# A change to a kernel

A Trainium2 kernel in raw Bass. Each change is traced through the code before it is run; then its result is given, and at the end why.

## The inputs

The reference program's inputs, by name, type and shape:

~~~text
r_dense_features: float32 [512, 128]
ids: int32 [512, 26]
tbl_0: float32 [125000, 128]
tbl_1: float32 [1250, 128]
tbl_2: float32 [1000, 128]
tbl_3: float32 [12500, 128]
tbl_4: float32 [1000, 128]
tbl_5: float32 [12500, 128]
tbl_6: float32 [1250, 128]
tbl_7: float32 [1000, 128]
tbl_8: float32 [1250, 128]
tbl_9: float32 [1000, 128]
tbl_10: float32 [1000, 128]
tbl_11: float32 [12500, 128]
tbl_12: float32 [1000, 128]
tbl_13: float32 [1000, 128]
tbl_14: float32 [12500, 128]
tbl_15: float32 [1000, 128]
tbl_16: float32 [1250, 128]
tbl_17: float32 [12500, 128]
tbl_18: float32 [1250, 128]
tbl_19: float32 [12500, 128]
tbl_20: float32 [1250, 128]
tbl_21: float32 [1000, 128]
tbl_22: float32 [1000, 128]
tbl_23: float32 [1000, 128]
tbl_24: float32 [1250, 128]
tbl_25: float32 [1000, 128]
W_top1: float32 [607, 512]
b_top1: float32 [512]
W_top2: float32 [512, 256]
b_top2: float32 [256]
W_top3: float32 [256, 1]
~~~

## The kernel

This version passes the check below.

~~~python
from contextlib import ExitStack
import concourse.bass as bass
import numpy as np
from concourse import mybir
F32 = mybir.dt.float32
F32R = mybir.dt.float32r
I32 = mybir.dt.int32
U32 = mybir.dt.uint32
ALU = mybir.AluOpType
ACT = mybir.ActivationFunctionType
P = 128
BATCH = 512
TILES = BATCH // P
DIM = 128
NUM_TABLES = 26
NODES = NUM_TABLES + 1
SLOTS = 32
QUAD = 32
TABLE_ROWS = [125000, 1250, 1000, 12500, 1000, 12500, 1250, 1000, 1250, 1000, 1000, 12500, 1000,
              1000, 12500, 1000, 1250, 12500, 1250, 12500, 1250, 1000, 1000, 1000, 1250, 1000]
FULL_CHUNKS = 8
ACT_CHUNK = FULL_CHUNKS - 1
LONG_CHUNKS = 2
NUM_PICKED = 14
PAIRS = NUM_PICKED // 2
SHORT_ROWS = P * FULL_CHUNKS
BY_ROWS = sorted((f for f, rows in enumerate(TABLE_ROWS) if rows <= P * (FULL_CHUNKS + LONG_CHUNKS)),
                 key=lambda f: TABLE_ROWS[f])[:NUM_PICKED]
LONG = [f for f in BY_ROWS if TABLE_ROWS[f] > SHORT_ROWS]
PICKED = LONG + [f for f in BY_ROWS if f not in LONG]
PASSES = []
for pair in range(PAIRS):
    if 2 * pair < len(LONG):
        PASSES.append((pair, SHORT_ROWS, LONG_CHUNKS, True, False))
        PASSES.append((pair, 0, FULL_CHUNKS, False, True))
    else:
        PASSES.append((pair, 0, FULL_CHUNKS, True, True))
NP = len(PASSES)
CHUNKS_OF = [n for _, _, n, _, _ in PASSES]
DVE_CHUNKS = [min(n, ACT_CHUNK) for n in CHUNKS_OF]
ACT_CHUNKS = [n - d for n, d in zip(CHUNKS_OF, DVE_CHUNKS)]
CHUNKS_BEFORE = [sum(CHUNKS_OF[:p]) for p in range(NP + 1)]
DVE_BEFORE = [sum(DVE_CHUNKS[:p]) for p in range(NP + 1)]
ACT_BEFORE = [sum(ACT_CHUNKS[:p]) for p in range(NP + 1)]
LAST_PASS = [max(p for p in range(NP) if PASSES[p][0] == pair) for pair in range(PAIRS)]
FIRST_PASS = [min(p for p in range(NP) if PASSES[p][0] == pair) for pair in range(PAIRS)]
LO_PIECE = 8
GATHERED = [f for f in range(NUM_TABLES) if f not in PICKED]
NODE_AT = [0] + [1 + f for f in PICKED + GATHERED]
FIRST_GATHERED = 1 + NUM_PICKED
IDS_RING = 2
PASS_RING = 3
TABLE_RING = 2 * PASS_RING
GROUPS = [[range(0, 4), range(4, 8), range(8, 12)] if t < TILES - 1 else
          [range(0, 4), range(4, 8), range(8, 10), range(10, 12)] for t in range(TILES)]
FIRST_GROUP = [sum(len(GROUPS[u]) for u in range(t)) for t in range(TILES)]
GROUP_AT = [(t, g) for t in range(TILES) for g in range(len(GROUPS[t]))]
GATHER_RING = 3
PICK_TURNS = {NP - 3: [(0, 0)], NP - 2: [(0, 1)], NP - 1: [(0, 2), (1, 0)]}
DENSE_PASS = 2
FREE_GATHERS = 20
GATHERS_A_PASS = 5
LATE_GATHER = 41
BREATH = 256
PAUSES = {41: 1, 45: 2}
LANDED = {0: 41, 2: 45}
LO_AFTER = [[0], [1], [2, 3]] + [[p + 1] for p in range(3, NP - 1)] + [[]]
def raw_slot(p):
    return 2 * ((p - NP) % PASS_RING)
ORDER = [[0, 1] if n == LONG_CHUNKS else [2, 3, 4, 5, 6, 7, 0, 1] for n in CHUNKS_OF]
def last_use(p, c):
    for q in range(p - 1, -1, -1):
        if c < CHUNKS_OF[q]:
            return CHUNKS_BEFORE[q] + ORDER[q].index(c) + 1
    return None
IN_COLUMNS = np.arange(P).reshape(2, 2, QUAD).transpose(0, 2, 1).reshape(P)
REPEATS = [0, 1, 9]
SLOT_NODE = list(range(NODES)) + REPEATS
LAYERS = [[(30, 23), (30, 19), (30, 5), (28, 1)],
          [(8, 2), (10, 7), (15, 11), (19, 15)]]
CHUNKS = 4
BIAS_QUAD, BIAS_ROW = 3, P - 1
H1, H2 = 512, 256
K1, K2 = H1 // P, H2 // P
H1_ACT = 3
PARTS = [(0, QUAD // 2), (QUAD // 2, QUAD)]
def pair_rows():
    held = {}
    for quads in LAYERS:
        for q, (rows, c0) in enumerate(quads):
            for k in range(CHUNKS):
                for r in range(rows):
                    held[QUAD * q + r, k] = (SLOT_NODE[r], c0 + k)
    at = {}
    for place, (i, c) in held.items():
        if i != c:
            at[min(i, c), max(i, c)] = place
    assert len(at) == NODES * (NODES - 1) // 2
    out = []
    for (i, c), (part, chunk) in at.items():
        a, b = sorted((NODE_AT[i], NODE_AT[c]))
        out.append((part, chunk, DIM + a * NODES - a * (a + 1) // 2 + (b - a - 1)))
    return out
def mover(t, g):
    return ["scalar", "scalar", "vector"][g] if t == 0 else ["scalar", "vector"][g % 2]
def group_number(t, g):
    return FIRST_GROUP[t] + g
def group_bank(t, g):
    return (1 + group_number(t, g)) % 2
def moved_count(engine, tile, group):
    return sum(mover(t, g) == engine for t, g in GROUP_AT if (t, g) <= (tile, group))
def pieces_of(t):
    return PARTS if t == 0 else [(0, QUAD)]
def pieces_before(t):
    return sum(len(pieces_of(u)) for u in range(t))
def build(nc, dense, ids, ids_picked, picked_tables, tables, w1, w2, last_weights, out):
    with ExitStack() as ctx:
        def sb(name, shape, dt=F32):
            return ctx.enter_context(nc.sbuf_tensor(name, shape, dt))
        def psum(name, shape):
            return ctx.enter_context(nc.psum_tensor(name, shape, F32))
        def sem(name):
            return ctx.enter_context(nc.semaphore(name))
        ids_sb = sb("ids_sb", [P, TILES, len(GATHERED)], I32)
        ids_row = sb("ids_row", [P, IDS_RING, 2, BATCH], I32)
        dense_sb = sb("dense_sb", [P, TILES, DIM])
        w2_sb = sb("w2_sb", [P, K1, H2])
        last_sb = sb("last_sb", [P, 2, K2])
        w3_sb, b2_sb = last_sb[:, 0], last_sb[:, 1]
        identity = sb("identity", [P, P])
        row_number = {0: sb("row_number", [P, FULL_CHUNKS]), SHORT_ROWS: sb("row_number_long", [P, LONG_CHUNKS])}
        minus_row = sb("minus_row", [P, FULL_CHUNKS])
        distance = sb("distance", [P, 2, BATCH])
        table_raw = sb("table_raw", [P, TABLE_RING, FULL_CHUNKS, DIM])
        table_hi = sb("table_hi", [P, 2, 2, FULL_CHUNKS, DIM], F32R)
        table_lo = sb("table_lo", [P, 2, 2, FULL_CHUNKS, DIM], F32R)
        onehot = sb("onehot", [P, FULL_CHUNKS, 2, BATCH], F32R)
        w1_slots = table_raw[:, 0:3].rearrange("p s c d -> p (s c d)")
        w1_sb = w1_slots.rearrange("p (c o) -> p c o", o=H1)
        breath = sb("breath", [P, BREATH])
        rows = sb("rows", [P, GATHER_RING, len(GATHERED), DIM])
        dense_t = sb("dense_t", [DIM, BATCH])
        cols = sb("cols", [DIM, BATCH, SLOTS])
        z = sb("z", [P, 2, CHUNKS, P])
        h1 = sb("h1", [P, 2, K1, P])
        h2 = sb("h2", [P, 2, K2, P])
        y_sb = sb("y_sb", [1, BATCH])
        dots_ps = psum("dots_ps", [P, QUAD, 2, SLOTS])
        acc_ps = [psum("acc_ps0", [P, 512]), psum("acc_ps1", [P, 512])]
        turn_ps = [psum("turn_ps0", [P, 4, P]), psum("turn_ps1", [P, 4, P])]
        spare = [dots_ps[:, 8 * i:8 * (i + 1)].rearrange("p b e c -> p (b e c)") for i in range(2)]
        def picked_ps(pair):
            return [acc_ps[0][:], acc_ps[1][:]] if (PAIRS - 1 - pair) % 2 == 0 else spare
        def h1_ps(o):
            return acc_ps[0][:, o * P:(o + 1) * P] if o < H1_ACT else acc_ps[1][:, 0:P]
        def h2_ps(t, o):
            if t >= TILES - 2:
                return turn_ps[o][:, 0, :]
            return acc_ps[0][:, 3 * P:4 * P] if o == 0 else acc_ps[1][:, P:2 * P]
        def y_ps(t):
            return turn_ps[1][0:1, 1, :] if t >= TILES - 2 else acc_ps[1][0:1, 2 * P:3 * P]
        ids_in = sem("ids_in")
        breathed = sem("breathed")
        ids_row_in = [sem(f"ids_row_in{i}") for i in range(IDS_RING)]
        dense_in = sem("dense_in")
        w1_in = sem("w1_in")
        w2_in = sem("w2_in")
        small_in = sem("small_in")
        table_in = [sem(f"table_in{i}") for i in range(TABLE_RING)]
        rows_in = [[sem(f"rows_in{t}_{g}") for g in range(len(GROUPS[t]))] for t in range(TILES)]
        ones_ready = sem("ones_ready")
        identity_ready = sem("identity_ready")
        numbers_ready = sem("numbers_ready")
        cleared = sem("cleared")
        hi_ready = sem("hi_ready")
        lo_ready = sem("lo_ready")
        onehot_ready = {"scalar": sem("onehot_ready_act"), "vector": sem("onehot_ready_dve")}
        distance_ready = sem("distance_ready")
        hi_used = sem("hi_used")
        chunk_done = sem("chunk_done")
        last_done = sem("last_done")
        picked_moved = sem("picked_moved")
        first_moved = sem("first_moved")
        rest_moved = sem("rest_moved")
        dense_turned = sem("dense_turned")
        dense_moved = sem("dense_moved")
        turned = sem("turned")
        turned_moved = {"scalar": sem("turned_moved_act"), "vector": sem("turned_moved_dve")}
        dots_done = sem("dots_done")
        under_moved = {"scalar": sem("under_moved_act"), "vector": sem("under_moved_dve")}
        z_ready = {"scalar": sem("z_ready_act"), "vector": sem("z_ready_dve")}
        w1_folded = sem("w1_folded")
        layer1_done = sem("layer1_done")
        h1_ready = {"scalar": sem("h1_ready_act"), "vector": sem("h1_ready_dve")}
        layer2_done = sem("layer2_done")
        h2_ready = {"scalar": sem("h2_ready_act"), "vector": sem("h2_ready_dve")}
        layer3_done = sem("layer3_done")
        y_moved = sem("y_moved")
        out_done = sem("out_done")
        block = ctx.enter_context(nc.Block())
        @block.sync
        def _(sp):
            def load_ids_row(pair):
                src = ids_picked[pair:pair + 1].to_broadcast([P, 2, BATCH])
                sp.dma_start(ids_row[:, pair % IDS_RING], src).then_inc(ids_row_in[pair % IDS_RING], 16)
            def load_tables(p):
                n = CHUNKS_OF[p]
                for i in range(2):
                    slot = raw_slot(p) + i
                    r0 = 2 * P * CHUNKS_BEFORE[p] + i * P * n
                    src = picked_tables[r0:r0 + P * n].rearrange("(p c) d -> p c d", c=n)
                    sp.dma_start(table_raw[:, slot, 0:n], src).then_inc(table_in[slot], 16)
            load_ids_row(0)
            load_tables(0)
            load_tables(1)
            load_ids_row(1)
            load_tables(2)
            sp.dma_start(dense_sb[:], dense).then_inc(dense_in, 16)
            sp.dma_start(w2_sb[:], w2).then_inc(w2_in, 16)
            sp.dma_start(last_sb[:], last_weights).then_inc(small_in, 16)
            for pair in range(IDS_RING, PAIRS):
                p = FIRST_PASS[pair]
                if p >= PASS_RING:
                    sp.wait_ge(lo_ready, p - PASS_RING + 1)
                    load_tables(p)
                last = LAST_PASS[pair - IDS_RING]
                sp.wait_ge(onehot_ready["vector"], DVE_BEFORE[last + 1])
                sp.wait_ge(onehot_ready["scalar"], ACT_BEFORE[last + 1])
                load_ids_row(pair)
            sp.wait_ge(lo_ready, NP - 1)
            sp.dma_start(w1_sb, w1).then_inc(w1_in, 16)
            sp.wait_ge(y_moved, TILES)
            sp.dma_start(out.rearrange("(o b) c -> o (b c)", o=1), y_sb[:]).then_inc(out_done, 16)
            sp.wait_ge(out_done, 16)
        @block.gpsimd
        def _(pool):
            nc.gpsimd.iota(row_number[0][:], pattern=[[1, FULL_CHUNKS]], base=0, channel_multiplier=FULL_CHUNKS,
                           allow_small_or_imprecise_dtypes=True).then_inc(numbers_ready, 1)
            nc.gpsimd.iota(row_number[SHORT_ROWS][:], pattern=[[1, LONG_CHUNKS]], base=SHORT_ROWS,
                           channel_multiplier=LONG_CHUNKS,
                           allow_small_or_imprecise_dtypes=True).then_inc(numbers_ready, 1)
            nc.gpsimd.iota(minus_row[:], pattern=[[-1, FULL_CHUNKS]], base=0, channel_multiplier=-FULL_CHUNKS,
                           allow_small_or_imprecise_dtypes=True).then_inc(numbers_ready, 1)
            nc.gpsimd.memset(identity[:], 1.0).then_inc(ones_ready, 1)
            pool.wait_ge(ones_ready, 1)
            nc.gpsimd.affine_select(out=identity[:], in_=identity[:], compare_op=ALU.is_equal, fill=0.0,
                                    base=0, pattern=[[-1, P]],
                                    channel_multiplier=1).then_inc(identity_ready, 1)
            pool.wait_ge(ids_in, 16)
            for t in range(TILES):
                for g, group in enumerate(GROUPS[t]):
                    for n in group:
                        k = t * len(GATHERED) + n
                        if t >= GATHER_RING:
                            old = [g0 for g0, group0 in enumerate(GROUPS[t - GATHER_RING]) if n in group0][0]
                            pool.wait_ge(turned, group_number(t - GATHER_RING, old) + 1)
                        if k in PAUSES:
                            pool.wait_ge(dots_done, 2 * (PAUSES[k] + 1))
                        if k >= FREE_GATHERS and (k - FREE_GATHERS) % GATHERS_A_PASS == 0:
                            pool.wait_ge(hi_used, min(4 + (k - FREE_GATHERS) // GATHERS_A_PASS, NP))
                        if k >= LATE_GATHER:
                            if k > LATE_GATHER:
                                pool.wait_ge(breathed, k - LATE_GATHER)
                            nc.gpsimd.memset(breath[:], 0.0).then_inc(breathed, 1)
                        index = bass.IndirectOffsetOnAxis(ap=ids_sb[:, t, n:n + 1].bitcast(U32), axis=0)
                        nc.gpsimd.indirect_dma_start(rows[:, t % GATHER_RING, n, :], None,
                                                     tables[GATHERED[n]][:, :], index).then_inc(rows_in[t][g], 16)
        def move_turned(engine, wait_ge, copy, t, g):
            if mover(t, g) != engine:
                return
            wait_ge(turned, group_number(t, g) + 1)
            n0, n1 = FIRST_GATHERED + GROUPS[t][g][0], FIRST_GATHERED + GROUPS[t][g][-1] + 1
            bank = turn_ps[group_bank(t, g)]
            copy(cols[:, t * P:(t + 1) * P, n0:n1].rearrange("d b n -> d n b"),
                 bank[:, 0:n1 - n0, :]).then_inc(turned_moved[engine], 1)
        def move_columns(copy, t, s, samples, layer):
            b0, b1 = samples
            for q, (rows_of, c0) in enumerate(LAYERS[layer]):
                src = dots_ps[QUAD * s:QUAD * s + rows_of, b0:b1, s % 2, c0 - 1:c0 - 1 + CHUNKS]
                last = copy(z[QUAD * q:QUAD * q + rows_of, t % 2, :, QUAD * s + b0:QUAD * s + b1],
                            src.rearrange("i b c -> i c b"))
            return last
        def move_under(engine, wait_ge, copy, t, i, s):
            wait_ge(dots_done, 2 * t + (i + 1 if len(pieces_of(t)) == 2 else 2))
            if t >= 2:
                wait_ge(layer1_done, 2 * (t - 1))
            if t == 0:
                wait_ge(cleared, 2)
            move_columns(copy, t, s, pieces_of(t)[i], 0).then_inc(under_moved[engine], 1)
        def move_over(engine, wait_ge, copy, t, i, s):
            wait_ge(under_moved[engine], 2 * (pieces_before(t) + i) + s // 2 + 1)
            move_columns(copy, t, s, pieces_of(t)[i], 1).then_inc(z_ready[engine], 1)
        @block.scalar
        def _(act):
            act.dma_start(ids_sb[:], ids).then_inc(ids_in, 16)
            def copy(dst, src):
                return nc.scalar.activation(dst, src, ACT.Copy)
            def split_hi(p):
                n = CHUNKS_OF[p]
                if p >= 2:
                    act.wait_ge(hi_used, p - 1)
                    act.wait_ge(lo_ready, p - 1)
                for i in range(2):
                    slot = raw_slot(p) + i
                    act.wait_ge(table_in[slot], 16 * (p // PASS_RING + 1))
                    copy(table_hi[:, p % 2, i, 0:n], table_raw[:, slot, 0:n]).then_inc(hi_ready, 1)
            def measure(p):
                pair = PASSES[p][0]
                act.wait_ge(ids_row_in[pair % IDS_RING], 16 * (pair // IDS_RING + 1))
                if ACT_BEFORE[p] == 0:
                    act.wait_ge(numbers_ready, 3)
                else:
                    act.wait_ge(onehot_ready["scalar"], ACT_BEFORE[p])
                nc.scalar.activation(distance[:], ids_row[:, pair % IDS_RING], ACT.Abs,
                                     bias=minus_row[:, ACT_CHUNK:ACT_CHUNK + 1]).then_inc(distance_ready, 1)
            def finish_onehot(p):
                used = last_use(p, ACT_CHUNK)
                if used:
                    act.wait_ge(chunk_done, used)
                act.wait_ge(distance_ready, ACT_BEFORE[p + 1])
                nc.scalar.activation(onehot[:, ACT_CHUNK], distance[:], ACT.Relu, bias=1.0,
                                     scale=-1.0).then_inc(onehot_ready["scalar"], 1)
            def move_picked(pair):
                act.wait_ge(chunk_done, CHUNKS_BEFORE[LAST_PASS[pair] + 1])
                for i in range(2):
                    place = 1 + 2 * pair + i
                    src = picked_ps(pair)[i]
                    if place in REPEATS:
                        copy(cols[:, :, NODES + REPEATS.index(place)], src)
                    copy(cols[:, :, place], src).then_inc(picked_moved, 1)
            def move_group(t, g):
                move_turned("scalar", act.wait_ge, copy, t, g)
            def move_dense(part):
                turned_ps = turn_ps[0][:].rearrange("d t b -> d (t b)")
                if part == 0:
                    act.wait_ge(dense_turned, 1)
                    copy(dense_t[:].rearrange("d (h e j) -> d h e j", e=2, j=QUAD),
                         turned_ps.rearrange("d (h j e) -> d h e j", e=2, j=QUAD)).then_inc(dense_moved, 1)
                else:
                    slot = 0 if part == 1 else NODES + REPEATS.index(0)
                    copy(cols[:, :, slot], turned_ps).then_inc(dense_moved, 1)
            split_hi(0)
            measure(1)
            finish_onehot(1)
            split_hi(1)
            for p in range(1, NP):
                if p >= 2:
                    measure(p)
                if p + 1 < NP:
                    split_hi(p + 1)
                if p >= 2:
                    finish_onehot(p)
                for t, g in PICK_TURNS.get(p - 1, ()):
                    move_group(t, g)
                if PASSES[p - 1][4]:
                    move_picked(PASSES[p - 1][0])
                if p - DENSE_PASS in (1, 2, 3):
                    move_dense(p - DENSE_PASS - 1)
            for t, g in PICK_TURNS.get(NP - 1, ()):
                move_group(t, g)
            act.wait_ge(last_done, 1)
            copy(cols[:, 0:P, NUM_PICKED - 1], picked_ps(PAIRS - 1)[0][:, 0:P]).then_inc(first_moved, 1)
            copy(cols[:, P:BATCH, NUM_PICKED - 1], picked_ps(PAIRS - 1)[0][:, P:BATCH]).then_inc(rest_moved, 1)
            for g in range(len(GROUPS[1])):
                if (1, g) not in PICK_TURNS[NP - 1]:
                    move_group(1, g)
            act.wait_ge(small_in, 16)
            def evacuate(t, i, s):
                move_under("scalar", act.wait_ge, copy, t, i, s)
                move_over("scalar", act.wait_ge, copy, t, i, s)
            def activate1(t):
                act.wait_ge(layer1_done, 2 * t + 1)
                if t >= 2:
                    act.wait_ge(layer2_done, 2 * (t - 1))
                nc.scalar.activation(h1[:, t % 2, 0:H1_ACT, :].rearrange("p k b -> p (k b)"),
                                     acc_ps[0][:, 0:H1_ACT * P], ACT.Relu).then_inc(h1_ready["scalar"], 1)
            def activate2(t):
                act.wait_ge(layer2_done, 2 * t + 1)
                if t >= 2:
                    act.wait_ge(layer3_done, t - 1)
                nc.scalar.activation(h2[:, t % 2, 0, :], h2_ps(t, 0), ACT.Relu,
                                     bias=b2_sb[:, 0:1]).then_inc(h2_ready["scalar"], 1)
            for i in range(2):
                evacuate(0, i, 0)
                evacuate(0, i, 2)
            move_group(2, 0)
            move_group(2, 2)
            for t in range(TILES):
                if t + 1 < TILES:
                    evacuate(t + 1, 0, 0)
                activate1(t)
                if t + 1 < TILES:
                    evacuate(t + 1, 0, 2)
                activate2(t)
                if t == 0:
                    move_group(3, 0)
                if t == 1:
                    move_group(3, 2)
        @block.vector
        def _(dve):
            copy = nc.vector.tensor_copy
            nc.vector.memset(z[0:QUAD * BIAS_QUAD], 0.0)
            nc.vector.memset(z[QUAD * BIAS_QUAD:P], 1.0).then_inc(cleared, 1)
            nc.vector.memset(cols[:, :, len(SLOT_NODE):SLOTS], 0.0).then_inc(cleared, 1)
            def make_onehot(p):
                pair, first_row = PASSES[p][0:2]
                dve.wait_ge(ids_row_in[pair % IDS_RING], 16 * (pair // IDS_RING + 1))
                for c in ORDER[p]:
                    if c == ACT_CHUNK:
                        continue
                    used = last_use(p, c)
                    if used:
                        dve.wait_ge(chunk_done, used)
                    nc.vector.tensor_scalar(onehot[:, c], ids_row[:, pair % IDS_RING],
                                            row_number[first_row][:, c:c + 1], None,
                                            ALU.is_equal).then_inc(onehot_ready["vector"], 1)
            def split_lo(p):
                n = CHUNKS_OF[p]
                slot = raw_slot(p)
                dve.wait_ge(hi_ready, 2 * p + 2)
                if p >= 2:
                    dve.wait_ge(chunk_done, CHUNKS_BEFORE[p - 1])
                for i in range(2):
                    for c0 in range(0, n, LO_PIECE):
                        part = slice(c0, min(c0 + LO_PIECE, n))
                        last = nc.vector.tensor_tensor(table_lo[:, p % 2, i, part], table_raw[:, slot + i, part],
                                                       table_hi[:, p % 2, i, part], ALU.subtract)
                last.then_inc(lo_ready, 1)
            def move_group(t, g):
                move_turned("vector", dve.wait_ge, copy, t, g)
            dve.wait_ge(numbers_ready, 3)
            for p in range(NP):
                make_onehot(p)
                for q in LO_AFTER[p]:
                    split_lo(q)
                for t, g in PICK_TURNS.get(p, ()):
                    move_group(t, g)
            dve.wait_ge(w1_in, 16)
            nc.vector.tensor_tensor(w1_sb[:, CHUNKS], w1_sb[:, CHUNKS], w1_sb[:, CHUNKS + 1],
                                    ALU.add).then_inc(w1_folded, 1)
            dve.wait_ge(last_done, 2)
            copy(cols[:, 0:P, NUM_PICKED], picked_ps(PAIRS - 1)[1][:, 0:P]).then_inc(first_moved, 1)
            for g in range(len(GROUPS[1])):
                if (1, g) not in PICK_TURNS[NP - 1]:
                    move_group(1, g)
            copy(cols[:, P:BATCH, NUM_PICKED], picked_ps(PAIRS - 1)[1][:, P:BATCH]).then_inc(rest_moved, 1)
            dve.wait_ge(small_in, 16)
            def under(t, i, s):
                move_under("vector", dve.wait_ge, copy, t, i, s)
            def over(t, i, s):
                move_over("vector", dve.wait_ge, copy, t, i, s)
            def activate1(t):
                dve.wait_ge(layer1_done, 2 * t + 2)
                if t >= 2:
                    dve.wait_ge(layer2_done, 2 * (t - 1))
                nc.vector.tensor_scalar(h1[:, t % 2, H1_ACT, :], h1_ps(H1_ACT), 0.0, None,
                                        ALU.max).then_inc(h1_ready["vector"], 1)
            def activate2(t):
                dve.wait_ge(layer2_done, 2 * t + 2)
                if t >= 2:
                    dve.wait_ge(layer3_done, t - 1)
                nc.vector.tensor_scalar(h2[:, t % 2, 1, :], h2_ps(t, 1), b2_sb[:, 1:2], 0.0,
                                        ALU.add, ALU.max).then_inc(h2_ready["vector"], 1)
            def move_y(t):
                dve.wait_ge(layer3_done, t + 1)
                copy(y_sb[:, t * P:(t + 1) * P], y_ps(t)).then_inc(y_moved, 1)
            for i in range(2):
                for s in (1, 3):
                    under(0, i, s)
                    over(0, i, s)
            move_group(2, 1)
            for t in range(TILES):
                if t >= 1:
                    move_y(t - 1)
                if t == 1:
                    move_group(3, 1)
                if t + 1 < TILES:
                    under(t + 1, 0, 1)
                    over(t + 1, 0, 1)
                    under(t + 1, 0, 3)
                activate1(t)
                if t + 1 < TILES:
                    over(t + 1, 0, 3)
                activate2(t)
                if t == 1:
                    move_group(3, 3)
            move_y(TILES - 1)
        @block.tensor
        def _(pe):
            def pick(p):
                pair, _, n, first, last_one = PASSES[p]
                sums = picked_ps(pair)
                pe.wait_ge(hi_ready, 2 * p + 2)
                if first and pair >= 2:
                    pe.wait_ge(picked_moved, 2 * (pair - 1))
                made_by_dve = [c for c in ORDER[p] if c != ACT_CHUNK]
                for c in ORDER[p]:
                    if c == ACT_CHUNK:
                        pe.wait_ge(onehot_ready["scalar"], ACT_BEFORE[p + 1])
                    else:
                        pe.wait_ge(onehot_ready["vector"], DVE_BEFORE[p] + made_by_dve.index(c) + 1)
                    for i in range(2):
                        last = nc.tensor.matmul(sums[i], table_hi[:, p % 2, i, c, :], onehot[:, c, i, :],
                                                start=first and c == ORDER[p][0], stop=False)
                last.then_inc(hi_used, 1)
                if p == DENSE_PASS:
                    turn_dense()
                for t, g in PICK_TURNS.get(p, ()):
                    turn(t, g)
                pe.wait_ge(lo_ready, p + 1)
                def low(i, c):
                    return nc.tensor.matmul(sums[i], table_lo[:, p % 2, i, c, :],
                                            onehot[:, c, i, :], start=False, stop=last_one and c == ORDER[p][-1])
                if p < NP - 1:
                    for c in ORDER[p]:
                        low(0, c)
                        low(1, c).then_inc(chunk_done, 1)
                else:
                    for i in range(2):
                        for c in ORDER[p]:
                            last = low(i, c)
                        last.then_inc(last_done, 1)
            def turn_dense():
                pe.wait_ge(dense_in, 16)
                for t in range(TILES):
                    last = nc.tensor.transpose(turn_ps[0][:, t, :], dense_sb[:, t, :], identity[:])
                last.then_inc(dense_turned, 1)
            def turn(t, g):
                m = group_number(t, g)
                pe.wait_ge(rows_in[t][g], 16 * len(GROUPS[t][g]))
                if m == 1:
                    pe.wait_ge(dense_moved, 3)
                if m >= 2:
                    engine = mover(*GROUP_AT[m - 2])
                    pe.wait_ge(turned_moved[engine], moved_count(engine, *GROUP_AT[m - 2]))
                for i, n in enumerate(GROUPS[t][g]):
                    last = nc.tensor.transpose(turn_ps[group_bank(t, g)][:, i, :], rows[:, t % GATHER_RING, n, :],
                                               identity[:])
                last.then_inc(turned, 1)
            def landed(count):
                for t, g in GROUP_AT:
                    first = t * len(GATHERED) + GROUPS[t][g][0]
                    if count - 8 < first < count:
                        pe.wait_ge(rows_in[t][g], 16 * min(len(GROUPS[t][g]), count - first))
            def dots(t, between=None):
                if t == 0:
                    pe.wait_ge(dense_moved, 3)
                    pe.wait_ge(picked_moved, NUM_PICKED - 2)
                    pe.wait_ge(first_moved, 2)
                    pe.wait_ge(cleared, 2)
                if t in LANDED:
                    landed(LANDED[t])
                if t == 1:
                    pe.wait_ge(rest_moved, 2)
                for engine in ("scalar", "vector"):
                    pe.wait_ge(turned_moved[engine], moved_count(engine, t, len(GROUPS[t]) - 1))
                for i, (b0, b1) in enumerate(PARTS):
                    for engine in ("scalar", "vector"):
                        if t == 1:
                            pe.wait_ge(z_ready[engine], 2 * (i + 1))
                        if t >= 2:
                            pe.wait_ge(z_ready[engine], 2 * pieces_before(t))
                    for b in range(b0, b1):
                        for g in range(2):
                            first = t * P + 2 * QUAD * g + 2 * b
                            two = cols[:, first:first + 2, :]
                            last = nc.tensor.matmul(dots_ps[2 * QUAD * g:2 * QUAD * (g + 1), b, :, 0:NODES - 1],
                                                    two.rearrange("d b n -> d (b n)"), two[:, :, 1:NODES],
                                                    start=True, stop=True)
                    last.then_inc(dots_done, 1)
                    if i == 0 and between:
                        between()
            def layer1_dense(t):
                if t == 0:
                    pe.wait_ge(w1_folded, 1)
                    pe.wait_ge(rest_moved, 2)
                for o in range(K1):
                    if t >= 1 and o == 0:
                        pe.wait_ge(h1_ready["scalar"], t)
                        pe.wait_ge(h2_ready["scalar"], min(t, TILES - 2))
                    if t >= 1 and o == H1_ACT:
                        pe.wait_ge(h1_ready["vector"], t)
                        pe.wait_ge(y_moved, min(t, TILES - 2))
                    nc.tensor.matmul(h1_ps(o), w1_sb[:, CHUNKS, o * P:(o + 1) * P],
                                     dense_t[:, t * P:(t + 1) * P], start=o in (0, H1_ACT), stop=False,
                                     skip_group_check=True)
            def layer1(t, blocks):
                pe.wait_ge(z_ready["scalar"], 2 * pieces_before(t + 1))
                pe.wait_ge(z_ready["vector"], 2 * pieces_before(t + 1))
                for o in blocks:
                    for c in range(CHUNKS):
                        last = nc.tensor.matmul(h1_ps(o), w1_sb[:, c, o * P:(o + 1) * P], z[:, t % 2, c, :],
                                                start=False, stop=(c == CHUNKS - 1), skip_group_check=True)
                last.then_inc(layer1_done, 1)
            def layer2(t):
                if t == 0:
                    pe.wait_ge(w2_in, 16)
                if t >= 1:
                    pe.wait_ge(y_moved, t)
                pe.wait_ge(h1_ready["scalar"], t + 1)
                for o in range(K2):
                    for k in range(K1):
                        if o == 0 and k == H1_ACT:
                            pe.wait_ge(h1_ready["vector"], t + 1)
                        last = nc.tensor.matmul(h2_ps(t, o), w2_sb[:, k, o * P:(o + 1) * P],
                                                h1[:, t % 2, k, :], start=(k == 0), stop=(k == K1 - 1))
                    last.then_inc(layer2_done, 1)
            def layer3(t):
                if t == 0:
                    pe.wait_ge(small_in, 16)
                pe.wait_ge(h2_ready["scalar"], t + 1)
                pe.wait_ge(h2_ready["vector"], t + 1)
                for k in range(K2):
                    last = nc.tensor.matmul(y_ps(t), w3_sb[:, k:k + 1], h2[:, t % 2, k, :],
                                            start=(k == 0), stop=(k == K2 - 1))
                last.then_inc(layer3_done, 1)
            pe.wait_ge(identity_ready, 1)
            for p in range(NP):
                pick(p)
            for g in range(len(GROUPS[1])):
                if (1, g) not in PICK_TURNS[NP - 1]:
                    turn(1, g)
            dots(0)
            layer1_dense(0)
            turn(2, 0)
            turn(2, 1)
            dots(1)
            turn(2, 2)
            for t in range(TILES):
                if t >= 1:
                    layer1_dense(t)
                if t + 1 == TILES:
                    layer3(t - 1)
                layer1(t, range(H1_ACT))
                layer1(t, (H1_ACT,))
                layer2(t)
                if t == 0:
                    def between():
                        layer3(0)
                        turn(3, 0)
                        turn(3, 1)
                    dots(2, between)
                if t == 1:
                    turn(3, 2)
                    turn(3, 3)
                    dots(3, lambda: layer3(1))
            layer3(TILES - 1)
def kernel(**inputs):
    import concourse.bacc as bacc
    from concourse.bass_utils import run_bass_kernel_spmd
    nc = bacc.Bacc("TRN2", target_bir_lowering=False, num_devices=1)
    arrays = {}
    def declare(name, a):
        a = np.ascontiguousarray(a)
        arrays[name] = a
        return nc.dram_tensor(name, a.shape, mybir.dt.from_np(a.dtype), kind="ExternalInput").ap()
    w = np.asarray(inputs["W_top1"])
    w1 = np.zeros((P, CHUNKS + 2, H1), w.dtype)
    part, chunk, row = np.array(pair_rows()).T
    w1[part, chunk] = w[row]
    w1[BIAS_ROW, 0] = inputs["b_top1"]
    w1[:, CHUNKS] = w[:DIM]
    w1[:, CHUNKS + 1] = w[-DIM:]
    order = (np.arange(TILES)[:, None] * P + IN_COLUMNS).reshape(BATCH)
    ids = np.asarray(inputs["ids"])[order]
    padded = np.zeros((2 * P * CHUNKS_BEFORE[NP], DIM), w.dtype)
    for p, (pair, first_row, n, _, _) in enumerate(PASSES):
        for i in range(2):
            part = np.asarray(inputs[f"tbl_{PICKED[2 * pair + i]}"])[first_row:first_row + P * n]
            r0 = 2 * P * CHUNKS_BEFORE[p] + i * P * n
            padded[r0:r0 + len(part)] = part
    out = nc.dram_tensor("out_y", (BATCH, 1), F32, kind="ExternalOutput").ap()
    build(nc,
          declare("dense", np.asarray(inputs["r_dense_features"])[order].reshape(TILES, P, DIM).transpose(1, 0, 2)),
          declare("ids", ids[:, GATHERED].reshape(TILES, P, len(GATHERED)).transpose(1, 0, 2)),
          declare("ids_picked", ids[:, PICKED].T.reshape(PAIRS, 2, BATCH)),
          declare("picked_tables", padded),
          {f: declare(f"tbl_{f}", inputs[f"tbl_{f}"]) for f in GATHERED},
          declare("w1", w1),
          declare("w2", np.asarray(inputs["W_top2"]).reshape(K1, P, H2).transpose(1, 0, 2)),
          declare("last_weights", np.stack([np.asarray(inputs["W_top3"]).reshape(K2, P).T,
                                            np.asarray(inputs["b_top2"]).reshape(K2, P).T], axis=1)),
          out)
    result = run_bass_kernel_spmd(nc, [arrays], core_ids=[0])
    return result.results[0]["out_y"]
~~~

## The check

Each version is built for the chip and then run in the instruction-level simulator with its race detector on. The run must end, and the outputs must be finite and agree with the reference within bounds. A version can fail by a data race, a semaphore race, a deadlock, NaN or inf, wrong values, a read of memory that it has not written, or a refusal by the build. The simulator fills memory that was never written with NaN and refuses most reads of bytes that still belong to an earlier tile.

## Change 1, to the kernel above

~~~diff
--- before.py
+++ after.py
@@ -577,10 +577,8 @@
                 for o in range(K1):
                     if t >= 1 and o == 0:
                         pe.wait_ge(h1_ready["scalar"], t)
-                        pe.wait_ge(h2_ready["scalar"], min(t, TILES - 2))
                     if t >= 1 and o == H1_ACT:
                         pe.wait_ge(h1_ready["vector"], t)
-                        pe.wait_ge(y_moved, min(t, TILES - 2))
                     nc.tensor.matmul(h1_ps(o), w1_sb[:, CHUNKS, o * P:(o + 1) * P],
                                      dense_t[:, t * P:(t + 1) * P], start=o in (0, H1_ACT), stop=False,
                                      skip_group_check=True)
@@ -595,7 +593,7 @@
             def layer2(t):
                 if t == 0:
                     pe.wait_ge(w2_in, 16)
-                if t >= 1:
+                if t == TILES - 1:
                     pe.wait_ge(y_moved, t)
                 pe.wait_ge(h1_ready["scalar"], t + 1)
                 for o in range(K2):
@@ -603,16 +601,19 @@
                         if o == 0 and k == H1_ACT:
                             pe.wait_ge(h1_ready["vector"], t + 1)
                         last = nc.tensor.matmul(h2_ps(t, o), w2_sb[:, k, o * P:(o + 1) * P],
-                                                h1[:, t % 2, k, :], start=(k == 0), stop=(k == K1 - 1))
+                                                h1[:, t % 2, k, :], start=(t >= TILES - 2 and k == 0),
+                                                stop=(k == K1 - 1), skip_group_check=True)
                     last.then_inc(layer2_done, 1)
             def layer3(t):
                 if t == 0:
                     pe.wait_ge(small_in, 16)
-                pe.wait_ge(h2_ready["scalar"], t + 1)
-                pe.wait_ge(h2_ready["vector"], t + 1)
-                for k in range(K2):
+                if 1 <= t < TILES - 2:
+                    pe.wait_ge(y_moved, t)
+                for k, engine in enumerate(("scalar", "vector")):
+                    pe.wait_ge(h2_ready[engine], t + 1)
                     last = nc.tensor.matmul(y_ps(t), w3_sb[:, k:k + 1], h2[:, t % 2, k, :],
-                                            start=(k == 0), stop=(k == K2 - 1))
+                                            start=(t >= TILES - 2 and k == 0), stop=(k == K2 - 1),
+                                            skip_group_check=True)
                 last.then_inc(layer3_done, 1)
             pe.wait_ge(identity_ready, 1)
             for p in range(NP):
@@ -626,25 +627,31 @@
             turn(2, 1)
             dots(1)
             turn(2, 2)
-            for t in range(TILES):
-                if t >= 1:
-                    layer1_dense(t)
-                if t + 1 == TILES:
-                    layer3(t - 1)
-                layer1(t, range(H1_ACT))
-                layer1(t, (H1_ACT,))
-                layer2(t)
-                if t == 0:
-                    def between():
-                        layer3(0)
-                        turn(3, 0)
-                        turn(3, 1)
-                    dots(2, between)
-                if t == 1:
-                    turn(3, 2)
-                    turn(3, 3)
-                    dots(3, lambda: layer3(1))
-            layer3(TILES - 1)
+            layer1(0, range(H1_ACT))
+            layer1(0, (H1_ACT,))
+            layer2(0)
+            layer1_dense(1)
+            def between():
+                layer3(0)
+                turn(3, 0)
+                turn(3, 1)
+            dots(2, between)
+            layer1(1, range(H1_ACT))
+            layer1(1, (H1_ACT,))
+            layer2(1)
+            turn(3, 2)
+            turn(3, 3)
+            layer1_dense(2)
+            dots(3, lambda: layer3(1))
+            layer1(2, range(H1_ACT))
+            layer1(2, (H1_ACT,))
+            layer2(2)
+            layer1_dense(3)
+            layer3(2)
+            layer1(3, range(H1_ACT))
+            layer1(3, (H1_ACT,))
+            layer2(3)
+            layer3(3)
 def kernel(**inputs):
     import concourse.bacc as bacc
     from concourse.bass_utils import run_bass_kernel_spmd
~~~

### Trace

1. The diff, hunk by hunk.
- `layer1_dense`: drops the waits on `h2_ready["scalar"]` and `y_moved` before writes to `acc_ps[0]` and `acc_ps[1]`.
- `layer2`: the `y_moved` wait remains only for t=3; `start` is now true only for t>=2, and `skip_group_check` is added.
- `layer3`: adds `y_moved >= t` for t=1; the two `h2_ready` waits move to one per k; `start` is true only for t>=2.
- Main sequence: unrolled. `layer1_dense(1)` now precedes `dots(2)`/`layer3(0)` and `layer1_dense(2)` precedes `dots(3)`/`layer3(1)`; `layer1_dense(3)` precedes `layer3(2)`, as before.

2. PSUM layout. Each `acc_ps` tensor is [128, 512] fp32, which is 2 KiB per partition or one bank. `acc_ps[0]` holds h1 blocks 0..2 in columns 0-383 and `h2_ps(t,0)` in 384-511 for t<2. `acc_ps[1]` holds h1 block 3 in 0-127, `h2_ps(t,1)` in 128-255 and y in row 0, 256-383, for t<2. For t>=2, h2 and y live in `turn_ps`.

3. Do the cleared `start` flags leave stale sums in h2? `layer1_dense(0)` has `start=o in (0, H1_ACT)`, and its M=128 output clears the bits of both full banks in all four quadrants. `layer2(0)` at k=0 therefore finds clear bits in its columns and overwrites, and k=1..3 add. `layer1_dense(1)` clears them again before `layer2(1)`. `layer2(2)` and `layer2(3)` start normally in `turn_ps`. The h2 values are right.

4. And y? `layer3(0)` runs after `layer1_dense(1)`, which cleared `acc_ps[1]`; its k=0 overwrites and k=1 adds. `layer1_dense(2)` clears again before `layer3(1)`. A `start` in `layer3(0)` would have cleared the dense partial's bits in quadrant 0 of h1 block 3, so false is the flag this order needs. `layer3(2)` and `layer3(3)` start in `turn_ps[1]`, after h2 there is complete. No wrong accumulation arises.

5. Are the bytes of h1, h2 and y protected against overwriting? `layer1_dense(1)` waits `h1_ready["scalar"] >= 1` and, at o=3, `h1_ready["vector"] >= 1`, so h1(0) has been read. `layer2(1)` waits `h1_ready["scalar"] >= 2`; on the scalar queue `activate2(0)` precedes `activate1(1)`, and ScalarE is strict FIFO. Block o=1 follows the vector wait of 2, with the same order on VectorE. `layer3(1)` waits `y_moved >= 1`, and `layer2(3)` waits 3 before `layer3(3)` reuses `y_ps`. Byte for byte, reuse is ordered.

6. Can the new order deadlock? `layer1_dense(1)` needs `activate1(0)`. On ScalarE that comes after `evacuate(1,0,0)`, which needs `dots(1)`, issued earlier. `activate2(0)` needs only `layer2(0)`. `move_y(0)` needs `layer3(0)`, inside `dots(2)`, whose z waits of 2*3=6 come from tile 1. `layer1_dense(2)` needs h1_ready of 2; VectorE first does `move_y(0)`, `move_group(3,1)` and most of tile 2's moves, all fed by `dots(2)`, and then `activate1(1)`. `turn(3,3)` needs group (3,1) moved, which precedes that activation. At the end, `layer2(3)` wants `y_moved` 3; `move_y(2)` follows `layer3(2)`, issued earlier. There is no cycle.

7. Does `layer1_dense(1)` meet a reader in the same bank? Tensor queue: `layer2(0)` block o=0 increments `layer2_done` to 1, block o=1 increments it to 2, then `layer1_dense(1)` o=0 waits only for `h1_ready["scalar"] >= 1`. That count was already required by `layer2(0)`, so it holds nothing back. ScalarE, after `act.wait_ge(layer2_done, 2 * t + 1)` with value 1, runs `nc.scalar.activation(h2[:, t % 2, 0, :], h2_ps(t, 0), ACT.Relu, ...)`, reading columns 384-511 of `acc_ps[0]` on 128 partitions. TensorE meanwhile may write columns 0-383 of that bank, all four quadrants.

8. Does anything else order that pair? The activation increments `h2_ready["scalar"]` to 1. The removed line waited for it; its next waiter is `layer3(0)`, now issued after `layer1_dense(1)`, inside `dots(2, between)`. In the reverse direction, ScalarE's read waits on nothing that `layer1_dense(1)` increments. So neither happens before the other. The Trainium skill's PSUM page states that a TensorE write and a ScalarE read in one bank × quadrant collide even at disjoint columns, with an error and wrong reads; disjoint columns are no protection.

9. The vector side of the same call. At o=3 the wait is `h1_ready["vector"] >= 1`, already required inside `layer2(0)`. VectorE's `activate2(0)` reads columns 128-255 of `acc_ps[1]` after `layer2_done >= 2`, the last increment before `layer1_dense(1)`. Three blocks of dense matmuls separate them in issue, but no semaphore does. A second unordered pair.

10. Later trips. `layer1_dense(2)` has the same gap against `activate2(1)`: `turn(3,2)` and `turn(3,3)` lie between and wait for moves of groups (3,0) and (3,1); ScalarE's `move_group(3,0)` follows `activate2(0)`, not `activate2(1)`. `layer1_dense(3)` is different: `h2_ps(2,·)` is in `turn_ps`, and y(1) in `acc_ps[1]` was read by `move_y(1)` before `activate1(2)` on VectorE, so that call is clean. `layer1_dense(2)` is likewise clean against `move_y(0)`.

11. `layer3`. At k=0 only `h2_ready["scalar"]` has been awaited, and the matmul writes y in `acc_ps[1]` row 0 (t<2) or `turn_ps[1]` row 0 (t>=2). VectorE's `activate2(t)` reads `h2_ps(t,1)` in that same bank, partitions 0-31 included; the vector wait comes only before k=1. For t=3 the call directly follows `layer2(3)`, so quadrant 0 of `turn_ps[1]` is another unordered pair.

12. Weighing. Accumulation bits, byte reuse and progress all hold. What fails is bank separation: steps 7-9 are met first, in `layer1_dense(1)`, then step 10 and step 11. These pairs lack an ordering on every schedule, although an actual overlap depends on timing. Only a detector that looks solely at overlapping bytes would let them through. The forecast is a data race in the form of a PSUM bank conflict on `acc_ps[0]` between TensorE's dense layer-1 write and ScalarE's read of h2.

Verdict before the run: it fails with a data race (chance of passing: 27 in 100).

### Result

The version failed with a data race.

~~~text
PsumBankConflict: PSUM bank conflict (core 0): Activation READ(acc_ps0) and the earlier PE WRITE(acc_ps0) both use PSUM bank 4, partitions 0-31, and nothing orders them: the earlier instruction is PE instruction #431 and engine Activation is only synchronized with PE instructions through #424.
Prior Instruction I-1390 :  PE Matmult out=[dt.float32@acc_ps0_set+256:[[512, 128], [1, 128]]] in=[dt.float32@dense_t_set+128:[[512, 128], [1, 128]], dt.float32@table_raw_set+2304:[[6144, 128], [1, 128]]] start_tensor_calc=False stop_tensor_calc=False tile_size=(128, 128) tile_position=(0, 0) 
Current Instruction I-479 : ACT Activation wait:S[layer2_done]>=1 out=[dt.float32@h2_set:[[512, 128], [1, 128]]] in=[dt.float32@acc_ps0_set+384:[[512, 128], [1, 128]], dt.float32@last_sb_set+2:[[4, 128], [1, 1]], 1, 0] func=ActivationFunctionType.Relu  update:S[h2_ready_act]++1
~~~

## Trying a fix

Step 7 found it: #424 ends `layer2(0)` block 0; #431, at `dense_t` +128 and `acc_ps0` +256, is `layer1_dense(1)`, o=2. Steps 9-11 need ordering too, as does `layer1`'s block 3 against `move_y(t-1)`, which step 5 missed.

~~~diff
--- before.py
+++ after.py
@@ -578,6 +578,8 @@
                     if t >= 1 and o == 0:
                         pe.wait_ge(h1_ready["scalar"], t)
+                        pe.wait_ge(h2_ready["scalar"], min(t, TILES - 2))
                     if t >= 1 and o == H1_ACT:
                         pe.wait_ge(h1_ready["vector"], t)
+                        pe.wait_ge(h2_ready["vector"], min(t, TILES - 2))
                     nc.tensor.matmul(h1_ps(o), w1_sb[:, CHUNKS, o * P:(o + 1) * P],
                                      dense_t[:, t * P:(t + 1) * P], start=o in (0, H1_ACT), stop=False,
@@ -586,4 +588,6 @@
                 pe.wait_ge(z_ready["scalar"], 2 * pieces_before(t + 1))
                 pe.wait_ge(z_ready["vector"], 2 * pieces_before(t + 1))
+                if t >= 1 and H1_ACT in blocks:
+                    pe.wait_ge(y_moved, min(t, TILES - 2))
                 for o in blocks:
                     for c in range(CHUNKS):
@@ -610,8 +614,8 @@
                 if 1 <= t < TILES - 2:
                     pe.wait_ge(y_moved, t)
-                for k, engine in enumerate(("scalar", "vector")):
+                for k, engine in ((1, "vector"), (0, "scalar")):
                     pe.wait_ge(h2_ready[engine], t + 1)
                     last = nc.tensor.matmul(y_ps(t), w3_sb[:, k:k + 1], h2[:, t % 2, k, :],
-                                            start=(t >= TILES - 2 and k == 0), stop=(k == K2 - 1),
+                                            start=(t >= TILES - 2 and k == 1), stop=(k == 0),
                                             skip_group_check=True)
                 last.then_inc(layer3_done, 1)
~~~

Each dense call now follows both h2 reads in its banks. `layer3` takes the vector half first, so its bank is free, and the start flag moves with it. Block 3 of `layer1` waits for y's move. Every awaited producer is fed by matmuls issued earlier, so no cycle appears. The remaining risk is another reader in a shared bank, or the accumulation bits without `start`; both looked ordered on recount. Chance of passing: 87 in 100.

The patched version passed the check.

The run confirms that the h2 reads are ordered and that outputs agree with the flags cleared; it was not run on a chip. The patch cures the fault, keeping the early dense calls but giving up their overlap with those h2 reads. "Steps 9-11 need ordering too" reaches too far for step 11 at t=1: `dots(3)` already waited for group (3,3), moved after `activate2(1)`. The try's pair of `layer1`'s block 3 and `move_y(t-1)` exists only at t=1 and t=2: y(2) lies in `turn_ps[1]`, so at t=3 the two share no bank. No run tested the `layer1` or `layer3` edits alone.

## Why change 1 failed

The rule, in the PSUM page of the Trainium skill: two engines on one bank and quadrant need an ordering, even at disjoint columns. Before the change `h2_ready["scalar"]` guarded `acc_ps[0]`, and `y_moved` guarded `acc_ps[1]`, since `move_y` follows `activate2` on VectorE.

On a chip, overlapping accesses raise `PSUM_COLLISION` and colliding reads mostly get wrong data, per that page; not run.

The trace in hindsight. The forecast was right. Steps 7 and 8 decided it: the same bank and the same ScalarE read as in the message, and the wait that the diff removes. The pairs of steps 9, 10 and 11 were not reported, since the run stopped at the first; the code supports them, except step 11 at t=1, which step 12 wrongly counts among the pairs without an ordering. The patched version orders them with `h2_ready` waits and the vector half first in `layer3`.

The trace missed two pairs: `layer1(1, (H1_ACT,))` writes `acc_ps[1]` while `move_y(0)` may read y there. Its `z_ready["vector"]` wait of 6 is met before `move_y(0)`. `layer1(2, (H1_ACT,))` against `move_y(1)` is alike. Step 5 checked bytes, not banks; the patched version adds a `y_moved` wait. The pass, with `start` still false for t<2, bears out the accumulation of steps 3 and 4 in the simulator.

To carry over. When matmul blocks are issued earlier and their waits dropped, list every tensor that shares a PSUM bank and 32-partition quadrant with the write, and find the ordering that covers each ScalarE or VectorE access to it; disjoint columns are no protection.
